# A change to a kernel

A Trainium2 kernel in raw Bass. Each change is traced through the code before it is run; then its result is given, and at the end why.

## The inputs

From the reference program:

~~~python
kernel_name = 'mk_recurrent_d2_jaxref_r8_475f19'
~~~

The reference program's inputs, by name, type and shape:

~~~text
L0_attn_hidden_states: float32 [8, 512, 128]
L0_attn_Wq: float32 [128, 256]
L0_attn_Wk: float32 [128, 256]
L0_attn_Wv: float32 [128, 128]
L0_attn_Wo: float32 [128, 128]
L0_ffn_w_gate: int32 [384, 128]
L0_ffn_w_up: int32 [384, 128]
L0_ffn_w_down: int32 [128, 384]
L1_attn_Wqa: float32 [128, 64]
L1_attn_Wqb: float32 [64, 128]
L1_attn_Wkva: float32 [128, 32]
L1_attn_Wkvb: float32 [32, 64]
L1_attn_Wout: float32 [128, 128]
L1_attn_bout: float32 [128]
L1_ffn_rms_w: float32 [128]
L1_ffn_gate_w: float32 [8, 128]
L1_ffn_W1: float32 [8, 128, 512]
L1_ffn_b1: float32 [8, 512]
L1_ffn_W2: float32 [8, 512, 128]
L1_ffn_b2: float32 [8, 128]
~~~

## The kernel

This version passes the check below. Parts that the changes do not touch are left out, as marked.

~~~python
from contextlib import ExitStack
import numpy as np
import concourse.bass as bass
import concourse.mybir as mybir
from concourse.alu_op_type import AluOpType as ALU
ACT = mybir.ActivationFunctionType
AX = mybir.AxisListType
F32 = mybir.dt.float32
BF16 = mybir.dt.bfloat16
I32 = mybir.dt.int32
P = 128
B, T, D = 8, 512, 128
NB = T // P
LN_EPS, ATT_EPS, RMS_EPS = 1e-5, 1e-5, 1e-6
H, FD, HD = 16, 16, 8
HID = 384
NC = HID // P
Q_SCALE = FD ** -0.5
INT_SCALE = float(np.float32(1.0 / 127.0))
GATE_TANH_SCALE, DOWN_SCALE = 0.5 * INT_SCALE, 0.5 * INT_SCALE ** 3
QUADS = H // 4
SLOTS = 10
RING = 4
GH = H // 2
PARTS = 6
Q_PART = (0, 0, 0, 1, 1, 2)
K_PART = (0, 1, 2, 0, 1, 0)
STACK_IN = 2 * PARTS * 16
KH = 4
QL, KVL = 64, 32
ROPE_BASE = 10000.0
HALF_ROWS = PARTS * HD
# ... lines 33 to 35 left out
E, FE = 8, 512
# ... lines 37 to 47 left out
TRING = 3
IN_RING = 5
ER = 2
SBUFS = 3
# ... lines 52 to 69 left out
PART1_AT, REST_AT, PARTS23_AT = (3, 5, 20, 24), (4, 6, 21, 25), (5, 12, 22, 26)
# ... lines 71 to 74 left out
CHOICE_STEPS, RANK_AT, PLACE_AT = (0, 1, 11, 12, 13, 14, 15, 16), 10, (14, 16, 18, 21)
LAST_CHOICE_STEPS, LAST_RANK_AT, LAST_PLACE_AT = (0, 1, 8, 9, 10, 11, 12, 13), 7, (11, 12, 13, 14)
# ... lines 77 to 90 left out
        if step in QK_AT:
# ... lines 92 to 95 left out
        if step in GATE_AT:
            out.append(("gate", t, GATE_AT.index(step)))
        if step in UP_AT:
# ... lines 99 to 117 left out
    for slot in range(SLOTS):
        for hh, jj, col in slot_parts(slot):
            if (hh, jj) == (h, j):
                return slot, col
EARLY = 2
Q_AT, V_AT = (5, 7, 9), 13
SUM_AT, PART1B_AT, SPLIT_AT, STACK_AT = (10, 11), (11, 12), (12, 21), 17
LATE_Q_AT, LATE_SUM_AT, LATE_STACK_AT = (16, 18, 21), (24, 25), 3
# ... lines 126 to 133 left out
def group_at(step):
    lo = first_bank(step - step % KH) % 2
    order = (0, 2, 1, 3) if lo else (2, 0, 3, 1)
# ... lines 137 to 187 left out
    for kind, after in (("tx", TX), ("th", TH), ("ty", TY)):
# ... lines 189 to 192 left out
    for step in range(STEPS):
# ... lines 194 to 205 left out
        self.sem, self.per = sem, per
    def after(self, b, k):
        return self.per * b + k + 1
def wait_for(eng, count, b, k):
    eng.wait_ge(count.sem, count.after(b, k))
class Region:
    def __init__(self, tensor, size):
        self.tensor, self.size, self.at = tensor, size, 0
    def restart(self):
        self.at = 0
# ... lines 216 to 226 left out
def program(nc, aps, out):
    with ExitStack() as ctx:
        sb = lambda name, shape, dt=F32: ctx.enter_context(nc.sbuf_tensor(name, shape, dt))
        sem = lambda name: ctx.enter_context(nc.semaphore(name))
# ... lines 231 to 233 left out
        rows = nc.dram_tensor("rows", (B * T, D), F32, kind="Internal").ap()
# ... lines 235 to 247 left out
        before = sb("before", [P, P])
        ones = sb("ones", [P, P])
        ident = sb("ident", [P, P])
# ... lines 251 to 273 left out
        mean_var = sb("mean_var", [P, 2, NB, 2])
        var_eps = sb("var_eps", [P, 2, NB])
        rstd = sb("rstd", [P, NB])
# ... lines 277 to 284 stand in the diff
        r_q = region("q_stack_probs", 4096)
        r_k = region("k_stack_tiles", 4096)
        r_v = region("v_ones_stack", 2048)
# ... lines 288 to 291 left out
        wqk_in = r_prep.take([D, 2, 2 * P])
        wqk = r_prep.take([D, 2, 2, P])
        wqk_first = r_prep.take([D, 2, P])
        w_int = r_prep.take([P, 2 * NC + NC, P], I32)
        w_rows = r_prep.take([P, 2 * NC + NC, P])
        rest = r_prep.take([P, 2, 2, T])
        xn = r_prep.take([P, NB, D])
        gate_up_T = r_ffn.take([D, 2 * NC, P], BF16)
        xn_parts = r_ffn.take([D, PARTS // 2, T], BF16)
        down_T = r_ffn.take([P, NC, D])
        gate_tanh = r_ffn.take([P, T])
        gate_silu = r_ffn.take([P, T])
        hidT = r_ffn.take([P, NC, T])
        f_tanh = r_ffn.take([P, T])
        squares = r_squares.take([P, 2, SLOTS, T])
        q_stack1 = r_q.take([P, H, T], BF16)
        k_stack1 = r_k.take([P, H, T], BF16)
        v_ones1 = r_v.take([P, NB, H, 32])
        parts = r_parts.take([P, 2, 3, 2, T], BF16)
# ... lines 311 to 322 left out
        q_stack = [r.take([P, GH, T], BF16) for r in (r_prep, r_ffn)]
# ... lines 324 to 360 left out
        ring = ctx.enter_context(nc.psum_tensor("ring_mr_pv", [P, RING, T], F32))
        av = ctx.enter_context(nc.psum_tensor("av_er", [P, 2, T], F32))
        misc = ctx.enter_context(nc.psum_tensor("misc", [P, MISC_BANKS, T], F32))
        mr, pv, er = ring, ring[:, MR], av
        assert MR == RING - 1 and ER == 2
        batch_in = [sem(f"batch_in{b}") for b in range(B)]
        wqk_sem = sem("wqk_in_done")
        w_sem = sem("w_in")
# ... lines 369 to 377 left out
        wqk_done = sem("wqk_done")
        w_scaled = sem("w_scaled")
        w_turned = sem("w_turned")
        w_copied = sem("w_copied")
# ... lines 382 to 389 left out
        part1_done = count("part1_done", 4)
        rest_done = count("rest_done", 4)
        part2_done = count("part2_done", 4)
        part3_done = count("part3_done", 4)
        v1_done = count("v1_done", 1)
        gate_tanh_done = count("gate_tanh_done", NC)
        gate_silu_done = count("gate_silu_done", NC)
        up_done = count("up_done", NC)
        f_tanh_done = count("f_tanh_done", 1)
# ... lines 399 to 405 stand in the diff
        av_done = count("av_done", QUADS)
        av_copied = count("av_copied", QUADS)
        den_done = count("den_done", QUADS)
# ... lines 409 to 474 left out
        read_by = {"xnT": xnT_done, "qk": rest_done, "gate": gate_silu_done, "up": up_done, "f": gate_done,
                   "v1": v1_done, "outT": o1_done, "oT1": oT1_done, "s1": sg_done, "xn2T": xn2T_done, "lg": choice, "rk": choice, "lt": lists_done,
                   "wT": wT_done, "wc": wc_done, "q": rope_mult, "v": v_done, "m": minus2_done, "o": o_done,
                   "oT": oT_done, "s": s_done, "tx": tileT_done, "th": pre_done, "ty": tile_done}
        def misc_bank_of(kind, b, k):
            return misc[:, MISC_AT[kind, b, k] % MISC_BANKS, :]
        def misc_wait(eng, kind, b, k):
            wait_for(eng, made[kind], b, k)
            return misc_bank_of(kind, b, k)
        def wait_read(eng, kind, b, k):
            wait_for(eng, read_by[kind], b, PER_READ.get(kind, k))
        def stacked(eng, b, g):
# ... lines 487 to 494 stand in the diff
            wait_for(eng, gate_done, B - 1, 0)
        block = ctx.enter_context(nc.Block())
        @block.sync
        def _(sp):
            def load_x(b):
                sp.dma_start(x_all[:, b], aps["L0_attn_hidden_states"][b].rearrange("(n p) d -> p n d", p=P))\
                    .then_inc(batch_in[b], 16)
            load = lambda dst, src: sp.dma_start(dst, src).then_inc(w_sem, 16)
            load2 = lambda dst, src: sp.dma_start(dst, src).then_inc(w2_sem, 16)
            load3 = lambda dst, src: sp.dma_start(dst, src).then_inc(experts_in, 16)
            load_x(0)
            sp.dma_start(wqk_in[:, 0], aps["L0_attn_Wq"]).then_inc(wqk_sem, 16)
            sp.dma_start(wqk_in[:, 1], aps["L0_attn_Wk"]).then_inc(wqk_sem, 16)
            load(w_int[:, 0:NC], aps["L0_ffn_w_gate"].rearrange("(c p) d -> p c d", p=P))
            load(w_int[:, NC:2 * NC], aps["L0_ffn_w_up"].rearrange("(c p) d -> p c d", p=P))
            load(w_int[:, 2 * NC:], aps["L0_ffn_w_down"].rearrange("d (c p) -> d c p", p=P))
# ... lines 511 to 513 left out
            def stack1(b, g, which):
                if b > 0:
                    wait_for(sp, scores1_done, b - 1, 2 * SLOTS * (g + 1) - 1)
                wait_for(sp, part3_done, b, 2 * g + 1)
                for i in which:
                    dst, order = ((q_stack1, Q_PART), (k_stack1, K_PART))[i]
# ... lines 520 to 531 stand in the diff
                load2(wqb_in[:], aps["L1_attn_Wqb"])
                load2(wkvb_in[QL:, :], aps["L1_attn_Wkvb"])
                load2(gate_in[:], aps["L1_ffn_gate_w"])
                load2(rms_w[:], aps["L1_ffn_rms_w"].rearrange("(d a) -> d a", a=1))
# ... lines 536 to 539 left out
            def fill():
                sp.wait_ge(nobody_done, 1)
                sp.dma_start(token_list.rearrange("(p c) a -> p (c a)", p=P), nobody).then_inc(filled, 16)
            def write_rows(b):
                wait_for(sp, rows_done, b, NB - 1)
                sp.dma_start(rows.rearrange("(b n p) d -> b p n d", n=NB, p=P)[b], row_out).then_inc(rows_written, 16)
            def load_experts():
                wait_for(sp, av_done, B - 1, QUADS - 1)
# ... lines 548 to 551 left out
                      .to_broadcast([P, E, D]))
                for e in range(E):
                    load3(experts[:, e, FE:2 * FE].rearrange("p (c d) -> p c d", c=EC),
# ... lines 555 to 562 stand in the diff
                if t == 0 and step == 10:
                    load_small()
                if step == 14 and 3 <= t + 3 < B:
# ... lines 566 to 574 left out
            def stack(b, n):
                k, s, r = n // 12, n % 12 // PARTS, n % PARTS
                if n == 0 and b < SBUFS:
                    sp.wait_ge(consts, b + 1)
                if n % 12 == 0:
                    wait_for(sp, part1b_done, b, k)
                    wait_for(sp, part3b_done, b, k)
                if n == 0 and b >= SBUFS:
                    wait_for(sp, scores_done, b - SBUFS, STEPS - 1)
                dst, src, rows, part = ((q_stack, q_parts, 64, Q_PART), (k_stack, k_parts, 16, K_PART))[k]
                row = 64 * s + HD * r
                sp.dma_start(dst[b % SBUFS][row:row + HD], src[rows * s:rows * s + rows, part[r]])\
                    .then_inc(stack_in.sem, 16)
            def max_rows(b, i):
                wait_for(sp, minus1_done, b, i)
                wait_for(sp, minus2_done, b, i)
                for part in range(2):
                    sp.dma_start(q_stack[b % SBUFS][MAX_ROW + part:P:64, :, P * i:P * i + P], minus_max[:, part, i])\
                        .then_inc(max_in[i].sem, 16)
            def fetch_weights(k):
                if k >= TRING:
                    wait_for(sp, tile_done, k - TRING, 0)
                expert = sp.value_load(tile_expert[0:1, k:k + 1], min_val=0, max_val=E - 1)
                sp.dma_start(w_tile[:, k % TRING], experts[:, expert, :]).then_inc(w_tile_in[k % TRING], 16)
            def load_y(b):
                if b == 0:
                    for i in range(IN_RING):
                        sp.wait_ge(tile_out_done[i], 16 * len(range(i, TILES, IN_RING)))
                    wait_for(sp, scores_done, B - 2, STEPS - 1)
                sp.dma_start(y[b], expert_out.rearrange("(b n p) d -> b p n d", n=NB, p=P)[b]).then_inc(batch_in[b], 16)
            def write_out(b):
                wait_for(sp, result_done, b, 0)
                sp.dma_start(out.rearrange("b (n p) d -> b p n d", p=P)[b], x_all[:, b]).then_inc(out_written, 16)
            def second_step(t, step):
# ... lines 609 to 611 left out
                at = STACK_AT if t + 2 < EARLY else LATE_STACK_AT
                if batch(t + 2) and at <= step < at + 12:
                    stack(t + 2, 2 * (step - at))
                    stack(t + 2, 2 * (step - at) + 1)
                if t == 0 and step == FETCH_FROM:
                    sp.wait_ge(table, TABLE_OPS)
                    sp.wait_ge(b1_ready, 1)
                    sp.wait_ge(experts_in, 12 * 16)
# ... lines 620 to 638 left out
            half = NB // 2
            for part in range(2):
                sp.wait_ge(last_done, part + 1)
                sp.dma_start(out.rearrange("b (n p) d -> b p n d", p=P)[B - 1][:, half * part:half * (part + 1)],
                             x_all[:, B - 1, half * part:half * (part + 1)]).then_inc(out_written, 16)
            sp.wait_ge(out_written, 16 * (B + 1))
        @block.tensor
        def _(pe):
            def take(kind, b, k):
                n = MISC_AT[kind, b, k]
                if n >= MISC_BANKS:
                    wait_read(pe, *MISC_USES[n - MISC_BANKS])
# ... lines 651 to 668 stand in the diff
                    wait_for(pe, masked1, b, 6 * c + 5)
                    if b > 0 or c >= 2:
                        wait_for(pe, av_copied, b, c - 2)
                    if c == 0:
# ... lines 673 to 678 stand in the diff
                                     squares[:, c % 2, slot, col:col + T - P * j],
                                     start=(j == 0), stop=(j == NB - 1), skip_group_check=True)
                if j == NB - 1:
                    last.then_inc(av_done.sem, 1)
            def turn_blocks(kind, b, k, source):
                bank = take(kind, b, k)
                for i in range(NB):
                    last = pe.transpose(bank[:, P * i:P * i + P], source(i), ident[:])
                last.then_inc(made[kind].sem, 1)
            def xn_cols(b):
                if b == 0:
                    pe.wait_ge(ident_done, 2)
                wait_for(pe, xn_done, b, NB - 1)
                turn_blocks("xnT", b, 0, lambda i: xn[:, i])
            def qk(b, k):
                i, g = QK[k]
                bank = take("qk", b, k)
# ... lines 696 to 714 stand in the diff
                    wait_for(pe, xn_split, b, 3)
                weights = gate_up_T[:, (NC if kind == "up" else 0) + u]
                for part in range(PARTS // 2):
                    last = pe.matmul(bank, weights, xn_parts[:, part], start=(part == 0), stop=(part == PARTS // 2 - 1))
                last.then_inc(made[kind].sem, 1)
            def down(b):
                bank = take("f", b, 0)
                wait_for(pe, up_done, b, NC - 1)
                for i in range(NB):
                    for u in range(NC):
                        last = pe.matmul(bank[:, P * i:P * i + P], hidT[:, u, P * i:P * i + P], down_T[:, u],
                                         start=(i == 0 and u == 0), stop=(u == NC - 1), skip_group_check=True)
# ... lines 727 to 732 stand in the diff
                last.then_inc(made["v1"].sem, 1)
            def out_rows(b, c):
                wait_for(pe, av_copied, b, c)
                turn_blocks("outT", b, c, lambda i: av_sb[:, P * i:P * i + P])
            def turn_o1(b):
                wait_for(pe, o1_done, b, QUADS - 1)
                turn_blocks("oT1", b, 0, lambda i: o_rows1[:, i])
            def project1(b):
                bank = take("s1", b, 0)
                wait_for(pe, oT1_done, b, 0)
                for i in range(NB):
                    last = pe.matmul(bank[:, P * i:P * i + P], oT1[:, P * i:P * i + P], wo[:], start=(i == 0),
                                     stop=True, skip_group_check=True)
                last.then_inc(made["s1"].sem, 1)
# ... lines 747 to 749 left out
            def turn_small():
                bank = take("wT", 0, 0)
                pe.wait_ge(w2_sem, W2_LOADS * 16)
                pe.transpose(bank[:, 0:E], gate_in[:], ident[0:E, 0:E])
                pe.transpose(bank[:, E:E + E * EC], b1_in[:], ident[0:E * EC, 0:E * EC])
                pe.transpose(bank[0:QL + KVL, P:P + D], wa[:], ident[:]).then_inc(made["wT"].sem, 1)
# ... lines 756 to 763 left out
            def route_logits(b):
# ... lines 765 to 767 left out
                for n in range(NB):
                    last = pe.matmul(bank[:, E * n:E * n + E], xn2T_all[:, b, P * n:P * n + P], gate_T[:],
                                     start=(n == 0), stop=True, skip_group_check=True)
                last.then_inc(made["lg"].sem, 1)
            def rank_tokens(b):
# ... lines 773 to 777 left out
                last = pe.matmul(bank[:, 0:NB * E], ones[:], cum[:, b % 2].rearrange("p n e -> p (n e)"), start=False,
                                 stop=True, skip_group_check=True)
                if b == B - 1:
                    last = pe.matmul(bank[:, NB * E:NB * E + E], ones[:], cum[:, B % 2, 0], start=False, stop=True,
                                     skip_group_check=True)
                last.then_inc(made["rk"].sem, 1)
            def first_step(t, step):
                if batch(t):
                    scores1(t, step)
                if step % SLOTS in ATTEND_AT:
# ... lines 788 to 794 stand in the diff
                        xn_cols(b)
                    elif kind == "qk":
                        qk(b, k)
# ... lines 798 to 805 left out
                    elif kind == "oT1":
# ... lines 807 to 830 left out
            def project_v(b):
                bank = take("v", b, 0)
                for i in range(NB):
                    last = pe.matmul(bank[:, 32 * i:32 * i + 32], xn2T_all[:, b, P * i:P * i + P],
                                     w_kv[:, 2 * KH * HD:], start=(i == 0), stop=True, skip_group_check=True)
                last.then_inc(made["v"].sem, 1)
            def max_scores(b, n):
# ... lines 838 to 845 left out
                else:
                    wait_for(pe, squares_done, B - 1, STEPS - RING + n)
                bank = mr[:, (MB * b + n) % MR, 0:heads * keys].rearrange("p (h k) -> p h k", h=heads)
                row = 64 * (h0 // GH)
# ... lines 850 to 854 left out
                for h in range(heads):
                    last = pe.matmul(bank[:, h, :],
# ... lines 857 to 859 left out
                last.then_inc(max_made.sem, 1)
            def turn_maxima(b, i):
                bank = take("m", b, i)
                wait_for(pe, max_done, b, last_bank(i))
                pe.transpose(bank[0:H, 0:P], maxima[:, i], ident[:]).then_inc(made["m"].sem, 1)
            def exp_scores(b, n):
# ... lines 866 to 872 left out
                h8, row = KH * (g % 2), 64 * (g // 2)
                rows = slice(row, row + HALF_ROWS + 2)
# ... lines 875 to 878 left out
            def weigh(b, u):
# ... lines 880 to 890 left out
                for g in range(KH):
                    last = pe.matmul(pv[32 * g:32 * g + 32, :], v_ones[b % SBUFS][:, j, g, :],
                                     probs[:, u % 2, g].rearrange("p h q -> p (h q)"), start=(j == 0), stop=(j == i),
                                     skip_group_check=True)
                last.then_inc(pv_unit.sem, 1)
            def turn_sums(b, i):
                bank = take("o", b, i)
                wait_for(pe, sums_done, b, i)
                for h in range(KH):
                    last = pe.transpose(bank[:, P * h:P * h + P], sums[:, h], ident[:])
                last.then_inc(made["o"].sem, 1)
# ... lines 902 to 904 left out
            def project_out(b):
# ... lines 906 to 909 left out
                for i in range(NB):
                    last = pe.matmul(bank[:, P * i:P * i + P], oT[:, P * i:P * i + P], w_out, start=(i == 0),
                                     stop=True, skip_group_check=True)
                last.then_inc(made["s"].sem, 1)
            def turn_lists():
                bank = take("lt", 0, 0)
                pe.wait_ge(lists_float, 1)
                pe.transpose(bank[:, 0:TILES], list_f, ident[0:TILES, 0:TILES]).then_inc(made["lt"].sem, 1)
            def tile_turn(k):
                bank = take("tx", k, 0)
                pe.wait_ge(tile_in_done[k % IN_RING], 16 * (k // IN_RING + 1))
                pe.transpose(bank[:, 0:P], tile_in[:, k % IN_RING, 0:D], ident[:]).then_inc(made["tx"].sem, 1)
            def tile_hidden(k):
# ... lines 923 to 925 left out
                for c in range(EC):
                    last = pe.matmul(bank[:, P * c:P * c + P], w_tile[:, k % TRING, P * c:P * c + P], tileT[:],
                                     start=(c == 0), stop=True, skip_group_check=True)
                last.then_inc(made["th"].sem, 1)
            def tile_back(k):
                bank = take("ty", k, 0)
                wait_for(pe, hid_done, k, 0)
                for c in range(EC):
                    last = pe.matmul(bank[:, 0:D], hid[:, c], w_tile[:, k % TRING, FE + D * c:FE + D * c + D],
                                     start=(c == 0), stop=(c == EC - 1))
                last.then_inc(made["ty"].sem, 1)
# ... lines 937 to 973 left out
        def _(act):
            def square(b, n):
                c, slot = divmod(n, SLOTS)
                wait_for(act, scores1_done, b, n)
                if slot == 0 and (b > 0 or c >= 2):
                    wait_for(act, av_done, b, c - 2)
                nc.scalar.activation(squares[:, c % 2, slot], ring[:, n % RING], ACT.Square)\
                    .then_inc(squares_done.sem, 1)
            def copy_xn(b):
# ... lines 983 to 986 left out
                nc.scalar.copy(xnT[:, b % 2], bank).then_inc(xnT_done.sem, 1)
            def part1(b, k):
                i, g = QK[k]
                bank = misc_wait(act, "qk", b, k)
# ... lines 991 to 1002 stand in the diff
                    wait_for(act, made["up"], b - 1, NC - 1)
                nc.scalar.copy(xn_parts[:, 0], xnT[:, b % 2]).then_inc(xn_split.sem, 1)
            def xn_part2(b):
                wait_for(act, xn_split, b, 1)
                nc.scalar.copy(xn_parts[:, 1], gate_tanh).then_inc(xn_split.sem, 1)
# ... lines 1008 to 1014 left out
            def copy_v1(b):
# ... lines 1016 to 1020 left out
                nc.scalar.copy(v_ones1[:, :, :, 0:HD], bank.rearrange("p (n h d) -> p n h d", n=NB, d=HD))\
# ... lines 1022 to 1027 left out
            def copy_o1(b):
                bank = misc_wait(act, "oT1", b, 0)
                nc.scalar.copy(oT1[:], bank).then_inc(oT1_done.sem, 1)
            def copy_post(b):
                bank = misc_wait(act, "xn2T", b, 0)
                nc.scalar.copy(xn2T_all[:, b], bank).then_inc(xn2T_done.sem, 1)
# ... lines 1034 to 1040 left out
            def take_results(t, step):
                if batch(t - 2) and step == EXP_AT:
                    exp_logits(t - 2)
                if batch(t + 1):
                    if step == XN_AT + 1:
# ... lines 1046 to 1053 stand in the diff
                    if step == SPLIT_XN_AT + 2:
                        xn_part2(t + 1)
                if batch(t):
# ... lines 1057 to 1067 left out
            def part1b(b, k):
# ... lines 1069 to 1071 left out
                dst, src = ((q_parts, roped), (k_parts, roped_k))[k]
                nc.scalar.copy(dst[:, 0], src[:, 0]).then_inc(part1b_done.sem, 1)
            def copy_v(b):
# ... lines 1075 to 1079 left out
                nc.scalar.copy(v_ones[b % SBUFS][:, :, :, 0:HD],
# ... lines 1081 to 1104 left out
            def copy_o(b):
                bank = misc_wait(act, "oT", b, 0)
                nc.scalar.copy(oT, bank).then_inc(oT_done.sem, 1)
# ... lines 1108 to 1139 left out
        def _(dve):
# ... lines 1141 to 1147 left out
            def normalise(b):
# ... lines 1149 to 1151 left out
                for i in range(NB):
                    nc.vector.tensor_scalar(xn[:, i], x_all[:, b, i], mean_var[:, 0, i, 0:1], rstd[:, i:i + 1],
                                            ALU.subtract, ALU.mult).then_inc(xn_done.sem, 1)
            def rest_of(b, k):
                i, g = QK[k]
                wait_for(dve, part1_done, b, k)
                if b > 0:
                    wait_for(dve, part3_done, b - 1, max(k, 1))
                nc.vector.tensor_tensor(rest[:, i, g], misc_bank_of("qk", b, k), parts[:, i, 0, g], ALU.subtract)\
                    .then_inc(rest_done.sem, 1)
            def split_first_keys():
                wait_for(dve, rest_done, 0, 1)
                wait_for(dve, part2_done, 0, 0)
                nc.vector.tensor_copy(parts[:, 1, 1, 0], rest[:, 1, 0]).then_inc(part2_done.sem, 1)
                wait_for(dve, part2_done, 0, 1)
# ... lines 1167 to 1178 stand in the diff
                        nc.vector.tensor_scalar(down_T[:, n - 2 * NC], src, DOWN_SCALE, None, ALU.mult).then_inc(w_copied, 1)
            def xn_rest(b):
                wait_for(dve, xn_split, b, 0)
                if b > 0:
                    wait_for(dve, gate_silu_done, b - 1, NC - 1)
                nc.vector.tensor_tensor(gate_tanh, xnT[:, b % 2], xn_parts[:, 0], ALU.subtract).then_inc(xn_split.sem, 1)
            def xn_part3(b):
                wait_for(dve, xn_split, b, 2)
                nc.vector.tensor_tensor(xn_parts[:, 2], gate_tanh, xn_parts[:, 1], ALU.subtract).then_inc(xn_split.sem, 1)
            def gated(b, u):
# ... lines 1189 to 1191 left out
                nc.vector.scalar_tensor_tensor(out=gate_silu, in0=gate_tanh, scalar=1.0, in1=misc_bank_of("gate", b, u),
                                               op0=ALU.add, op1=ALU.mult).then_inc(gate_silu_done.sem, 1)
            def times_up(b, u):
# ... lines 1195 to 1198 left out
                nc.vector.tensor_tensor(hidT[:, u], bank, gate_silu, ALU.mult).then_inc(up_done.sem, 1)
            def gate_f(b):
                bank = misc_bank_of("f", b, 0)
# ... lines 1202 to 1204 left out
                nc.vector.scalar_tensor_tensor(out=gate_all[:, b % 2], in0=f_tanh.rearrange("p (n d) -> p n d", n=NB),
                                               scalar=1.0, in1=bank.rearrange("p (n d) -> p n d", n=NB),
                                               op0=ALU.add, op1=ALU.mult).then_inc(gate_done.sem, 1)
            def copy_av(b, c):
# ... lines 1209 to 1211 left out
                nc.vector.tensor_copy(av_sb[:], av[:, c % 2]).then_inc(av_copied.sem, 1)
            def divide1(b, c):
# ... lines 1214 to 1218 left out
                if c == 0 and b > 0:
                    wait_for(dve, made["oT1"], b - 1, 0)
                for i in range(NB):
                    o = o_rows1[:, i, 32 * c:32 * c + 32].rearrange("p (h d) -> p h d", d=HD)
                    ins = nc.vector.tensor_tensor(o, bank[:, i, :, 0:HD],
                                                  rden1[:, i, :, None].to_broadcast([P, 4, HD]), ALU.mult)
                ins.then_inc(o1_done.sem, 1)
            def finish(b):
# ... lines 1227 to 1229 left out
                nc.vector.scalar_tensor_tensor(out=sg, in0=bank, scalar=0.5, in1=gate_all[:, b % 2],
                                               op0=ALU.mult, op1=ALU.mult).then_inc(sg_done.sem, 1)
# ... lines 1232 to 1250 left out
            def rows_of(b):
                wait_for(dve, rms_step, b, 4)
                for i in range(NB):
                    nc.vector.tensor_scalar(row_out[:, i], x_all[:, b, i], mean_var[:, 1, i, 0:1], rms[:, 4, i:i + 1],
                                            ALU.subtract, ALU.mult).then_inc(rows_done.sem, 1)
# ... lines 1256 to 1322 left out
            def table_rows():
                table_of(nc.vector.tensor_copy(my_number, token[:, 0:1]))
                table_of(nc.vector.tensor_scalar(my_over, ends[:, 1, 4:4 + E - 1], my_number, None, ALU.is_le))
                table_of(nc.vector.tensor_tensor(my_shift, my_over, room[:, 0:E - 1], ALU.mult))
# ... lines 1327 to 1334 left out
            def small_weights(which):
                dve.wait_ge(w2_sem, W2_LOADS * 16)
                q_of = wqb_in[:].rearrange("k (s h p e) -> k e s p h", s=2, h=GH, p=HD // 2, e=2)
                kv_of = wkvb_in[QL:].rearrange("k (s g p e v) -> k v e s p g", s=2, g=KH // 2, p=HD // 2, e=2, v=2)
                for swap in range(2) if which < 2 else ():
                    if swap != which:
                        continue
                    q_to = wqb[:, swap].rearrange("k (s p e h) -> k e s p h", s=2, e=2, h=GH)
# ... lines 1343 to 1357 left out
            def small_turned():
                bank = misc_wait(dve, "wT", 0, 0)
                nc.vector.tensor_scalar(gate_T[:], bank[:, 0:E], rms_w[:, 0:1], None, ALU.mult).then_inc(wT_done.sem, 1)
                nc.vector.tensor_copy(b1_T[:], bank[:, E:E + E * EC].rearrange("p (e c) -> p e c", c=EC))\
                    .then_inc(wT_done.sem, 1)
                nc.vector.tensor_copy(wa_T[:], bank[0:QL + KVL, P:P + D]).then_inc(wT_done.sem, 1)
            def keep_combined():
                bank = misc_wait(dve, "wc", 0, 0)
# ... lines 1366 to 1378 stand in the diff
                if batch(t):
                    if step == LAST_PART_AT:
                        xn_part3(t)
# ... lines 1382 to 1400 left out
                if t == 1 and step == 4:
                    dve.wait_ge(masks_done, 18)
                    nc.vector.tensor_scalar(eighths[:], number[:, 0:E], 1.0 / E, None, ALU.mult).then_inc(eighths_done, 1)
# ... lines 1404 to 1420 left out
                at = CHOICE_STEPS if t - 2 < B - 1 else LAST_CHOICE_STEPS
                if batch(t - 2) and step in at:
                    choose(t - 2, len(LOGIT_STEPS) + at.index(step))
# ... lines 1424 to 1426 left out
            def rope(b, k):
# ... lines 1428 to 1434 left out
                else:
                    for swap in range(2):
                        rows = slice(KH * HD * swap, KH * HD * (swap + 1))
# ... lines 1438 to 1479 left out
            def tile_hid(k):
# ... lines 1481 to 1483 left out
                nc.vector.scalar_tensor_tensor(out=hid, in0=pre_tanh, scalar=1.0, in1=pre, op0=ALU.add,
                                               op1=ALU.mult).then_inc(hid_done.sem, 1)
# ... lines 1486 to 1492 left out
            def combine(b):
                wait_for(dve, y_tanh_done, b, NB - 1)
                nc.vector.scalar_tensor_tensor(out=y_tanh[:, b], in0=y_tanh[:, b], scalar=1.0, in1=y[b], op0=ALU.add,
                                               op1=ALU.mult).then_inc(y_silu_done.sem, 1)
            def times_s(b):
                wait_for(dve, y_silu_done, b, 0)
                wait_for(dve, s_scaled, b, 0)
                nc.vector.tensor_tensor(y_tanh[:, b], y_tanh[:, b], xn2T_all[:, b].rearrange("p (n d) -> p n d", n=NB),
                                        ALU.mult).then_inc(gated_done.sem, 1)
# ... lines 1502 to 1513 left out
            def finish_last():
                b, half = B - 1, NB // 2
                bank = misc_wait(dve, "s", b, 0).rearrange("p (n d) -> p n d", n=NB)
                dve.wait_ge(last_ready, 3)
                for part in range(2):
                    rows_now = slice(half * part, half * (part + 1))
                    nc.vector.tensor_tensor(y_tanh[:, b, rows_now], bank[:, rows_now], y_tanh[:, b, rows_now], ALU.mult)\
                        .then_inc(last_ready, 1)
                    dve.wait_ge(last_ready, 4 + part)
                    nc.vector.tensor_tensor(x_all[:, b, rows_now], x_all[:, b, rows_now], y_tanh[:, b, rows_now], ALU.add)\
                        .then_inc(last_done, 1)
            def second_step(t, step):
# ... lines 1526 to 1561 left out
                        finish_last()
                for k in tiles_at(t, step, TM):
                    tile_hid(k)
# ... lines 1565 to 1570 stand in the diff
            factors = (Q_SCALE, 1.0)
            def order_weights(i, g):
                nc.vector.tensor_scalar(wqk[:, i, g].rearrange("d (f h) -> d h f", h=GH),
# ... lines 1574 to 1581 stand in the diff
            normalise(0)
            for i in range(2):
                order_weights(i, 0)
# ... lines 1585 to 1595 left out
        def _(pool):
# ... lines 1597 to 1604 left out
            def parts23(b, k):
# ... lines 1606 to 1609 left out
                g.tensor_scalar(parts[:, i, 1, grp], rest[:, i, grp], 1.0, 1.0, ALU.mult, ALU.mult)\
                    .then_inc(part2_done.sem, 1)
                wait_for(pool, part2_done, b, k)
                g.tensor_tensor(parts[:, i, 2, grp], rest[:, i, grp], parts[:, i, 1, grp], ALU.subtract)\
                    .then_inc(part3_done.sem, 1)
# ... lines 1615 to 1648 left out
            def add_up(b, n):
# ... lines 1650 to 1655 left out
                dst = cum[:, b % 2, n + 1] if n < NB - 1 else cum[:, 1 - b % 2, 0]
                g.tensor_tensor(dst, cum[:, b % 2, n], onehot[:, NB * b + n], ALU.add).then_inc(cum_step.sem, 1)
# ... lines 1658 to 1663 left out
            def second_masks(n):
# ... lines 1665 to 1667 left out
                if n < 2:
                    rows = slice(64 * n, 64 * n + 64)
# ... lines 1670 to 1679 left out
                elif n == 2:
                    wait_for(pool, part3_done, 1, 3)
                    for tile_row in range(2):
                        rows = slice(64 * tile_row, 64 * tile_row + 64)
# ... lines 1684 to 1693 left out
            def first_step(t, step):
# ... lines 1695 to 1710 left out
                at = PLACE_AT if t - 2 < B - 1 else LAST_PLACE_AT
# ... lines 1712 to 1739 left out
            def rope_sum(b, k):
                dst = (roped, roped_k)[k]
                wait_for(pool, rope_mult, b, 1 + k)
                g.tensor_tensor(dst[:, 0], dst[:, 0], dst[:, 1], ALU.add).then_inc(rope_add.sem, 1)
            def split(b, k):
                dst, to = ((roped, q_parts), (roped_k, k_parts))[k]
# ... lines 1746 to 1841 left out
    both = np.stack([np.repeat(cos, 2, axis=0), np.stack([-sin, sin], axis=1).reshape(HD, T)], axis=1)
# ... lines 1843 to 1855 left out
~~~

## The check

Each version is built for the chip and then run in the instruction-level simulator with its race detector on. The run must end, and the outputs must be finite and agree with the reference within bounds. A version can fail by a data race, a semaphore race, a deadlock, NaN or inf, wrong values, a read of memory that it has not written, or a refusal by the build. The simulator fills memory that was never written with NaN and refuses most reads of bytes that still belong to an earlier tile.

## Change 1, to the kernel above

~~~diff
--- before.py
+++ after.py
@@ -277,8 +277,11 @@
         av_sb = sb("av_sb", [P, T])
         den = sb("den", [P, NB, 4])
         rden1 = sb("rden1", [P, NB, 4])
+        head_of = sb("head_of", [P, 2])
         o_rows1 = sb("o_rows1", [P, NB, D])
         oT1 = sb("oT1", [P, T])
+        first_q = av_sb[0:64]
+        first_k = [oT1[0:64], o_rows1.rearrange("p n d -> p (n d)")[0:64]]
         r_prep = region("prep_project", 6656)
         r_ffn = region("ffn_stack", 4608)
         r_squares = region("squares_experts", 10240)
@@ -399,7 +402,9 @@
         gate_done = count("gate_done", 1)
         xn_split = count("xn_split", 4)
         stack1_in = [count(f"stack1_in{g}", STACK_IN) for g in range(2)]
-        first_in = [sem(f"first_in{half}") for half in range(2)]
+        first_in = sem("first_in")
+        first_heads = sem("first_heads")
+        head_of_done = sem("head_of_done")
         scores1_done = count("scores1_done", STEPS)
         squares_done = count("squares_done", STEPS)
         masked1 = count("masked1", QUADS * 6)
@@ -487,8 +492,9 @@
             if b > 0 or g > 0:
                 wait_for(eng, stack1_in[g], b - 1 if g == 0 else b, STACK_IN - 1)
             else:
-                for half in range(2):
-                    eng.wait_ge(first_in[half], STACK_IN)
+                eng.wait_ge(first_in, STACK_IN)
+        def turned_weights(n):
+            return av[:, n // NB % 2, P * (n % NB):P * (n % NB) + P]
         def prep_over(eng):
             wait_for(eng, part3_done, B - 1, 3)
         def ffn_over(eng):
@@ -520,12 +526,11 @@
                     for r, part in enumerate(order):
                         sp.dma_start(dst[FD * r:FD * r + FD, GH * g:GH * g + GH, :], parts[:, i, part, g, :])\
                             .then_inc(stack1_in[g].sem, 16)
-            def stack_first_queries():
-                wait_for(sp, part3_done, 0, 0)
-                for half in range(2):
-                    for r, part in enumerate(Q_PART):
-                        sp.dma_start(q_stack1[FD * r:FD * r + FD, 4 * half:4 * half + 4, :],
-                                     parts[64 * half:64 * half + 64, 0, part, 0, :]).then_inc(first_in[half], 16)
+            def stack_first_heads():
+                for i, (dst, order) in enumerate(((q_stack1, Q_PART), (k_stack1, K_PART))):
+                    wait_for(sp, part3_done, 0, i)
+                    for r, part in enumerate(order):
+                        sp.dma_start(dst[FD * r:FD * r + FD, 4:GH, :], parts[64:128, i, part, 0, :]).then_inc(first_in, 16)
             def load_small():
                 load2(wa[:, 0:QL], aps["L1_attn_Wqa"])
                 load2(wa[:, QL:], aps["L1_attn_Wkva"])
@@ -555,8 +560,8 @@
                           aps["L1_ffn_W2"][e].rearrange("(c p) d -> p c d", p=P))
             def first_step(t, step):
                 if t == -1 and step == 8:
-                    stack_first_queries()
-                if t == -1 and step == 9:
+                    stack_first_heads()
+                if t == -1 and step == 7:
                     load_x(2)
                 if step == 0 and batch(t):
                     stack1(t, 1, (0, 1))
@@ -651,18 +656,23 @@
                 return misc_bank_of(kind, b, k)
             def scores1(b, n):
                 c, slot = divmod(n, SLOTS)
-                if slot == 0 and c < 2 and b == 0:
-                    pe.wait_ge(first_in[c], STACK_IN)
+                if slot == 0 and c == 0 and b == 0:
+                    pe.wait_ge(first_heads, 3)
+                elif slot == 0 and c == 1 and b == 0:
+                    pe.wait_ge(first_in, STACK_IN)
                 elif slot == 0 and c % 2 == 0:
                     stacked(pe, b, c // 2)
                 if STEPS * b + n >= RING:
                     wait_for(pe, squares_done, b, n - RING)
-                else:
-                    pe.wait_ge(w_copied, 3 * NC)
                 for hh, j, col in slot_parts(slot):
                     h, w = 4 * c + hh, T - P * j
-                    last = pe.matmul(ring[:, n % RING, col:col + w], k_stack1[0:PARTS * FD, h, P * j:P * j + P],
-                                     q_stack1[0:PARTS * FD, h, P * j:T], start=True, stop=True)
+                    rows = slice(32 * (hh // 2), 32 * (hh // 2) + 32)
+                    if b == 0 and c == 0:
+                        last = pe.matmul(ring[:, n % RING, col:col + w], first_k[hh % 2][rows, P * j:P * j + P],
+                                         first_q[rows, P * j:T], start=True, stop=True)
+                    else:
+                        last = pe.matmul(ring[:, n % RING, col:col + w], k_stack1[0:PARTS * FD, h, P * j:P * j + P],
+                                         q_stack1[0:PARTS * FD, h, P * j:T], start=True, stop=True)
                 last.then_inc(scores1_done.sem, 1)
             def attend(b, c, j):
                 if j == 0:
@@ -673,6 +683,7 @@
                         wait_for(pe, v1_done, b, 0)
                         if b == 0:
                             pe.wait_ge(v_ones1_done, 2)
+                            pe.wait_ge(w_copied, 3 * NC)
                 for hh in range(4):
                     slot, col = slot_of(hh, j)
                     last = pe.matmul(av[32 * hh:32 * hh + 32, c % 2, P * j:T], v_ones1[:, j, 4 * c + hh, :],
@@ -696,19 +707,17 @@
                 if k == 0:
                     wait_for(pe, xnT_done, b, 0)
                     if b == 0:
-                        pe.wait_ge(wqk_done, 4)
+                        pe.wait_ge(wqk_done, 6)
                     elif b == 1:
-                        pe.wait_ge(wqk_done, 6)
+                        pe.wait_ge(wqk_done, 8)
                 weights = wqk_first[:, i] if b == 0 and g == 0 else wqk[:, i, g]
                 pe.matmul(bank, weights, xnT[:, b % 2], start=True, stop=True).then_inc(made["qk"].sem, 1)
             def turn_weights():
                 pe.wait_ge(w_scaled, 1)
                 for n in range(3 * NC):
-                    if n >= RING:
-                        pe.wait_ge(w_copied, n - RING + 1)
-                    pe.transpose(ring[:, n % RING, 0:P], w_rows[:, n], ident[:]).then_inc(w_turned, 1)
-                pe.wait_ge(w_copied, 3 * NC)
-                pe.wait_ge(w_sem, 5 * 16)
+                    if n >= 2 * NB:
+                        pe.wait_ge(w_copied, n - 2 * NB + 1)
+                    pe.transpose(turned_weights(n), w_rows[:, n], ident[:]).then_inc(w_turned, 1)
             def gate_up(kind, b, u):
                 bank = take(kind, b, u)
                 if kind == "gate" and u == 0:
@@ -727,6 +736,8 @@
                 last.then_inc(made["f"].sem, 1)
             def values(b):
                 bank = take("v1", b, 0)
+                if b == 0:
+                    pe.wait_ge(w_sem, 5 * 16)
                 for i in range(NB):
                     last = pe.matmul(bank[:, P * i:P * i + P], xnT[:, b % 2, P * i:P * i + P], wv[:], start=(i == 0),
                                      stop=True, skip_group_check=True)
@@ -788,7 +799,7 @@
                     b, c = quad_of(t, step, 1)
                     if batch(b):
                         attend(b, c, ATTEND_AT.index(step % SLOTS))
-                if t == -1 and step == 9:
+                if t == 0 and step == 4:
                     turn_weights()
                 for kind, b, k in first_events(t, step):
                     if kind == "xnT":
@@ -991,12 +1002,8 @@
                 if b > 0:
                     stacked(act, b - 1, g)
                 nc.scalar.copy(parts[:, i, 0, g], bank).then_inc(part1_done.sem, 1)
-            def stack_first_keys():
-                wait_for(act, part3_done, 0, 1)
-                for half in range(2):
-                    for r, part in enumerate(K_PART):
-                        act.dma_start(k_stack1[FD * r:FD * r + FD, 4 * half:4 * half + 4, :],
-                                      parts[64 * half:64 * half + 64, 1, part, 0, :]).then_inc(first_in[half], 16)
+            def keep_first_queries():
+                nc.scalar.copy(first_q, misc_bank_of("qk", 0, 0)[0:64]).then_inc(first_heads, 1)
             def xn_part1(b):
                 wait_for(act, xnT_done, b, 0)
                 if b > 0:
@@ -1046,8 +1053,8 @@
                         copy_xn(t + 1)
                     if step in PART1_AT:
                         part1(t + 1, PART1_AT.index(step))
-                    if t == -1 and step == 8:
-                        stack_first_keys()
+                    if t == -1 and step == PART1_AT[0]:
+                        keep_first_queries()
                 if batch(t + 1):
                     if step == SPLIT_XN_AT:
                         xn_part1(t + 1)
@@ -1167,12 +1174,17 @@
                 wait_for(dve, part3_done, 0, 0)
                 nc.vector.tensor_tensor(parts[:, 1, 2, 0], rest[:, 1, 0], parts[:, 1, 1, 0], ALU.subtract)\
                     .then_inc(part3_done.sem, 1)
+            def keep_first_keys():
+                dve.wait_ge(head_of_done, 6)
+                for odd in range(2):
+                    nc.vector.tensor_scalar(first_k[odd], misc_bank_of("qk", 0, 1)[0:64], head_of[0:64, odd:odd + 1], None,
+                                            ALU.mult).then_inc(first_heads, 1)
             def ffn_weights():
                 dve.wait_ge(w_sem, 5 * 16)
                 nc.vector.tensor_copy(w_rows, w_int).then_inc(w_scaled, 1)
                 for n in range(3 * NC):
                     dve.wait_ge(w_turned, n + 1)
-                    src = ring[:, n % RING, 0:P]
+                    src = turned_weights(n)
                     if n < 2 * NC:
                         nc.vector.tensor_copy(gate_up_T[:, n], src).then_inc(w_copied, 1)
                     else:
@@ -1366,13 +1378,14 @@
                 nc.vector.tensor_copy(w_q[:], bank[:, 0:2 * P].rearrange("d (s c) -> d s c", s=2)).then_inc(wc_done.sem, 1)
                 nc.vector.tensor_copy(w_kv[:], bank[:, 2 * P:2 * P + 3 * KH * HD]).then_inc(wc_done.sem, 1)
             def first_step(t, step):
-                if t == -1 and step == 9:
+                if t == 0 and step == 4:
                     ffn_weights()
                 if batch(t + 1):
                     if step in REST_AT:
                         rest_of(t + 1, REST_AT.index(step))
                     if t == -1 and step == REST_AT[1]:
                         split_first_keys()
+                        keep_first_keys()
                 if batch(t + 1):
                     if step == SPLIT_XN_AT + 1:
                         xn_rest(t + 1)
@@ -1565,6 +1578,12 @@
                 for b, i in sums_at(t, step):
                     copy_sums(b, i)
             nc.vector.memset(minus_half[:], -0.5).then_inc(half_done, 1)
+            for odd in range(2):
+                nc.vector.memset(head_of[:, odd:odd + 1], float(odd)).then_inc(head_of_done, 1)
+            dve.wait_ge(head_of_done, 2)
+            for odd in range(2):
+                for row in (0, 32):
+                    nc.vector.memset(head_of[row:row + FD, odd:odd + 1], 1.0 - odd).then_inc(head_of_done, 1)
             norm_stats(0)
             nc.vector.memset(v_ones1, 0.0).then_inc(v_ones1_done, 1)
             dve.wait_ge(wqk_sem, 32)
@@ -1574,8 +1593,10 @@
                                         wqk_in[:, i, P * g:P * g + P].rearrange("d (h f) -> d h f", f=FD),
                                         factors[i], None, ALU.mult).then_inc(wqk_done, 1)
             for i in range(2):
-                nc.vector.tensor_scalar(wqk_first[:, i].rearrange("d (a f h) -> d a h f", a=2, h=4),
-                                        wqk_in[:, i, 0:P].rearrange("d (a h f) -> d a h f", a=2, f=FD),
+                nc.vector.tensor_scalar(wqk_first[:, i, 0:64], wqk_in[:, i, 0:64], factors[i], None, ALU.mult)\
+                    .then_inc(wqk_done, 1)
+                nc.vector.tensor_scalar(wqk_first[:, i, 64:P].rearrange("d (f h) -> d h f", h=4),
+                                        wqk_in[:, i, 64:P].rearrange("d (h f) -> d h f", f=FD),
                                         factors[i], None, ALU.mult).then_inc(wqk_done, 1)
             for i in range(2):
                 order_weights(i, 1)
~~~

### Trace

1. Hunks in order.
   - New SBUF `head_of` [P,2]; `first_q` aliases `av_sb[0:64]`; `first_k` aliases `oT1[0:64]` and `o_rows1[0:64]`.
   - Semaphores: `first_in` becomes one, and `first_heads` and `head_of_done` are new.
   - `stacked` waits once; `turned_weights(n)` names 128-column pieces of `av`'s two banks.
   - SP: `stack_first_heads` replaces `stack_first_queries`; `load_x(2)` moves from step 9 to 7.
   - PE: `scores1` gets new waits and a quad 0 path; `attend` and `values` gain waits; `qk` counts change to 6 and 8; `turn_weights` moves to t=0 step 4 and into `av`.
   - ACT: `stack_first_keys` goes and `keep_first_queries` comes.
   - DVE: `keep_first_keys`, the moved `ffn_weights`, the `head_of` memsets and the split `wqk_first`.

2. `head_of` space: 2 fp32 are 8 bytes per partition, growth too small to sum. The aliases cost nothing.

3. `head_of` contents. Two memsets over all rows write 0.0 to column 0 and 1.0 to column 1, raising `head_of_done` to 2. After `wait_ge(head_of_done, 2)`, rows 0:16 and 32:48 get `1.0 - odd`: column 0 becomes 1, column 1 becomes 0. There are four such memsets, so the count reaches 6, and `keep_first_keys` waits for 6. Column 0 selects rows 0-15 and 32-47; column 1 selects 16-31 and 48-63. Start partitions are 0 and 32. All of it lies on DVE, whose same-engine hazards are covered by these waits.

4. `wqk_first` layout. Columns 0:64 are copied unpermuted, so output row 16h+f is head h, for heads 0-3. Columns 64:128 go to `(f h)` with h=4, so row 64+4f+(h-4). In the new stack, `parts[64:128, i, part, 0, :]` goes to `dst[FD*r:FD*r+FD, 4:GH, :]`: 64 source rows in (f,h) order against 16 partitions by 4 heads, matching the old half 1 order. Heads 4-7 are served.

5. `wqk_done` counts. Before: 2 `wqk_first` instructions, then `order_weights(i, 1)` for two i, total 4 for b=0; then `order_weights(i, 0)` makes 6. Now 4 + 2 = 6, and the later two make 8. `qk` waits 6 and 8, which agrees.

6. Scores of quad 0. `rows = slice(32*(hh//2), ...+32)`: hh=0,1 take rows 0-31, hh=2,3 rows 32-63. `first_k[hh%2]` zeroes the other head in the pair, so the 32-row contraction gives one head's product. For hh=0: `first_k[0]` rows 0-15 nonzero, head 0. For hh=3: `first_k[1]` rows 48-63, head 3. Both operands start at the same partition, 0 or 32. The operands are fp32 with K=32, legal row tiles. fp32 is not less precise than the split bf16 sum.

7. Row tiles and banks: could matmuls from row tiles 0 and 32 land in one PSUM bank? The PSUM page of the Trainium skill states that two TensorE writes from different row tiles of one tiling mode into one bank × quadrant raise a collision, and software must keep them apart. A slot may hold several parts from `slot_parts`, whose body is left out. T - P*j widths are 512, 384, 256, 128; four heads total 5120 columns over 10 slots of 512, so slots are full. Width 512 fills four slots, 384+128 four and 256+256 two. The 256 pair must hold two heads' j=2; the 384+128 slots could pair either the same or different heads. If the two 256 parts are heads 0,1 and 2,3 they share a row tile. The pairing is not printed. Does the simulator check TensorE against itself? Its race detector reports accesses that nothing orders. This stays an open point.

8. Who writes `first_q` and `first_k` first? ACT's `keep_first_queries` copies rows 0:64 of the "qk" 0 bank at step `PART1_AT[0]`, 3, after `part1` in the same engine, which performed `misc_wait(act, "qk", 0, 0)`. DVE's `keep_first_keys` reads bank "qk" 0,1 after `rest_of(0, 1)`, which waited `part1_done` and thus the matmul. Three increments of `first_heads` arrive: 1 + 2; PE waits 3.

9. Bank reuse: may PE overwrite those misc banks while these copies still read? `read_by["qk"]` is `rest_done`. Bank (0,0) is reusable once `rest_done` reaches 1, raised by DVE after `part1_done` 1. ACT's `keep_first_queries` follows `part1` in order but nothing makes the successor wait for it. The same holds for DVE's keys: `rest_done` 2 fires before `keep_first_keys`, behind `split_first_keys`, which waits for Pool. The successor in that bank is the event `MISC_BANKS` uses later. PSUM has 8 banks; ring takes 4 and `av` 2, so `MISC_BANKS` is 2. Use order at t=-1: xnT is use 0, qk0 use 1, qk1 use 2, and so on if nothing else intervenes. Use 3 takes qk0's bank, use 4 qk1's bank.

10. Which events are these? `PART1_AT` is (3, 5, 20, 24), so the third qk matmul comes near step 19 or 20. `qk` for k=2 would be use 3 unless xnT of another batch or a "gate" intervenes. Is there an order from `keep_first_queries` to PE before then? ACT's own queue: PE's use 3 waits `rest_done` 1 for (0,0), which ACT's copy does not precede. Does PE meanwhile wait on something later from ACT or DVE? At t=-1 `batch(t)` is false, so `scores1` does not run, and the `first_heads` wait belongs to t=0. `qk(0, 2)` waits only `take`, since its `k == 0` waits are not repeated. Its own consumer is ACT, but the write comes before that.

11. For keys: use 4, `qk(0, 3)` by the same count, waits `wait_read` of use 2, `rest_done` 2, which precedes `keep_first_keys` on DVE. But `take` of `qk(0,3)` follows on PE only `qk(0,2)`, whose own waits are `rest_done` 1. `rest_done` 2 is raised before `split_first_keys`, which waits `part3_done` from Pool; `keep_first_keys` then reads the bank with no later event PE awaits. Could an intervening event change the use? If "xnT" of batch 1 or a "v1"/"gate" use fell between, it would wait the same `read_by` of the older use, so in `take` the overwriter changes name only. In `take`, any use two places on waits only the `rest_done` count.
   The alternative that closes it: an overwriter whose own later wait covers the copies. "gate" u=0 waits `xn_split` 4 (ACT and DVE in-order steps), but `take` and its waits all precede the matmul, and `SPLIT_XN_AT` after step 6 would put `xn_rest` behind `keep_first_keys` on DVE and `xn_part1` behind `keep_first_queries` on ACT. So if gate 0 preceded, in PE order, the overwrite, both copies would be ordered. The event list and `SPLIT_XN_AT` are left out. With `PART1_AT` entries 20 and 24, the two later qk events lie far after; the gate events of batch 0 belong to t=0 (`xn_part3(t)` runs under `batch(t)`), hence after.

12. Which use comes third at t=-1? xnT(0), qk 0, qk 1, qk 2, qk 3; `values` is for t≥0 or late. `qk(0,2)` therefore overwrites qk0's bank, waiting `rest_done` 1. DVE's `rest_of(0,0)` waits `part1_done` 1 only, while ACT's extra read runs alongside. `qk(0,2)` is also behind `qk(0,1)`, whose take waits xnT's reader `xnT_done`. No wait names `first_heads`.

13. Does another chain help? `wqk_done` 6 is early. `xn_split`'s only PE wait is in gate. So the order holds by step timing alone, which the race detector does not accept, unless `PER_READ` or an unseen line in `take` intervenes; `take` is printed up to its `wait_read`, and the two or so lines that name `read_by` give `rest_done`.

14. Other places. `av` reuse: `attend` of b=0 waits `w_copied` 9 before its first write, so the weight transposes are read. `turned_weights` 8 reuses bank 0 after `w_copied` 1, and piece 0 only; DVE copies piece 1 of bank 0 while PE writes piece 0 for n=8. That is one bank with PE writing and DVE reading. Likewise n=1's transpose goes to bank 0 while DVE reads piece 0: DVE waits only `w_turned` n+1, and PE runs 8 transposes with no wait. The earlier code used a different bank, `ring[:, n % RING]`, for every n up to 3. Now transposes 0-3 share bank 0, all quadrants. The PSUM page says TensorE writing and VectorE reading one bank × quadrant at once is a collision, and disjoint columns do not save it. DVE's read of n=0 after `w_turned` 1 meets PE's transpose 1 with nothing ordering it.

15. Aliases later: `av_sb` is first written by `copy_av(0,0)` after quad 0 attends, behind its scores; `o_rows1` by `divide1` and `oT1` by `copy_o1` come later still.

16. Forecast: step 14 stands on printed lines and holds on every schedule: PE writes pieces 1-3 of `av` bank 0 while DVE may read piece 0. Steps 9-13 add a possible second unordered pair in the misc banks. Both are races, of which the bank conflict is the firmer.

Verdict before the run: it fails with a data race (chance of passing: 21 in 100).

### Result

The version failed with a data race.

~~~text
PsumBankConflict: PSUM bank conflict (core 0): DVE READ(misc) and the earlier Activation READ(misc) both use PSUM bank 7, partitions 0-31, and nothing orders them: the earlier instruction is Activation instruction #3 and engine DVE is only synchronized with Activation instructions through #2.
Prior Instruction I-7550 : ACT TensorCopy out=[dt.float32@av_sb_set:[[512, 64], [1, 512]]] in=[dt.float32@misc_set+512:[[1024, 64], [1, 512]]]  update:S[first_heads]++1
Current Instruction I-9754 : DVE TensorTensor wait:S[part1_done]>=1 out=[dt.float32@prep_project_set+3584:[[6656, 128], [1, 512]]] in=[dt.float32@misc_set+512:[[1024, 128], [1, 512]], dt.bfloat16@parts_rows_set:[[6144, 128], [1, 512]]] op=AluOpType.subtract  update:S[rest_done]++1
~~~

## Trying a fix

The message names two reads of PSUM bank 7, which holds "qk" (0, 0). Activation's I-7550 is `keep_first_queries`, which raises `first_heads`; DVE's I-9754 is `rest_of(0, 0)`, which waits only for `part1_done` 1, raised one ACT instruction earlier. The change added the copy behind `part1` without a DVE wait. `rest_of(0, 0)` must wait for `first_heads` 1; its `rest_done` then also covers the copy for the next PE writer. `keep_first_keys` has the matching slip: it reads its bank after `rest_done` 2 has released it, so it belongs before `rest_of(0, 1)`, behind `part1_done` 2. `turned_weights` puts transposes 0 to 3 in one `av` bank while DVE reads piece 0. Alternating banks, with `w_copied` at n - 1 before transpose n, keeps the engines apart.

~~~diff
--- before.py
+++ after.py
@@ -495,5 +495,5 @@
                 eng.wait_ge(first_in, STACK_IN)
         def turned_weights(n):
-            return av[:, n // NB % 2, P * (n % NB):P * (n % NB) + P]
+            return av[:, n % 2, 0:P]
         def prep_over(eng):
             wait_for(eng, part3_done, B - 1, 3)
@@ -716,6 +716,6 @@
                 pe.wait_ge(w_scaled, 1)
                 for n in range(3 * NC):
-                    if n >= 2 * NB:
-                        pe.wait_ge(w_copied, n - 2 * NB + 1)
+                    if n >= 2:
+                        pe.wait_ge(w_copied, n - 1)
                     pe.transpose(turned_weights(n), w_rows[:, n], ident[:]).then_inc(w_turned, 1)
             def gate_up(kind, b, u):
@@ -1163,4 +1163,6 @@
                 i, g = QK[k]
                 wait_for(dve, part1_done, b, k)
+                if b == 0 and k == 0:
+                    dve.wait_ge(first_heads, 1)
                 if b > 0:
                     wait_for(dve, part3_done, b - 1, max(k, 1))
@@ -1177,4 +1179,5 @@
             def keep_first_keys():
                 dve.wait_ge(head_of_done, 6)
+                wait_for(dve, part1_done, 0, 1)
                 for odd in range(2):
                     nc.vector.tensor_scalar(first_k[odd], misc_bank_of("qk", 0, 1)[0:64], head_of[0:64, odd:odd + 1], None,
@@ -1382,9 +1385,10 @@
                     ffn_weights()
                 if batch(t + 1):
+                    if t == -1 and step == REST_AT[1]:
+                        keep_first_keys()
                     if step in REST_AT:
                         rest_of(t + 1, REST_AT.index(step))
                     if t == -1 and step == REST_AT[1]:
                         split_first_keys()
-                        keep_first_keys()
                 if batch(t + 1):
                     if step == SPLIT_XN_AT + 1:
~~~

ACT's copy needs nothing from DVE's later work, so the new wait adds no cycle, and both `rest_done` counts now follow every read of their banks. The transposes and copies form a two-bank handshake: transpose n needs copy n - 2 only. No space is added. What remains rests on left-out lines: whether the first gate matmul follows the moved weight copies, and whether one score slot mixes row tiles. Chance of passing: 72 in 100.

The patched version passed the check.

The run confirms that the patched version passes the check; it was not run on a chip. The `first_heads` wait cures the reported pair. The earlier key copies and the alternating `av` banks were not run alone, so the run does not show that the check needs either; by the code each closes a missing order. The print also leaves open whether one quad 0 score slot mixes row tiles 0 and 32: `slot_parts` is left out, and on a chip queue order alone does not keep such writes to one bank apart. Given up are the overlap of ACT's copy with `rest_of(0, 0)` and PE's lead of up to eight transposes, now two. Issuing the query copy on DVE, behind `part1_done` 1 and before `rest_of(0, 0)`, would also order those reads and keep `rest_done` 1 behind both.

## Why change 1 failed

The rule comes from the message and from the PSUM page of the Trainium skill: ScalarE and VectorE on one bank and quadrant at once conflict, reads against reads included. Before the change `part1` was ACT's one printed read of that bank, and its own increment was what `rest_of` waited for.

On a chip the two reads can overlap; the page measured `PSUM_COLLISION` and wrong data for ScalarE-read with VectorE-read. Harm is therefore possible, not only a checker objection.

The trace in hindsight. Right outcome, wrong pair. The trace led with step 14, the `av` bank shared by transposes and copies, and ranked it firmer. The reported pair is ACT's read against DVE's read of the "qk" (0, 0) bank. Step 12 came closest: "while ACT's extra read runs alongside" names both reads, yet pursues only PE's overwrite.

Step 14's pair was real in the code, since DVE waited `w_turned` n+1 while PE ran on; the run stopped without showing it. The patched version alternates the banks and waits for `w_copied` n - 1. The missing order of steps 9 to 13 is closed there too: `rest_of(0, 0)` waits for the query copy, and the key copies precede `rest_of(0, 1)`. Neither was seen as a fault in a run.

Steps 7 and 10 to 13 rested on left-out lines.

To carry over. When a change adds a second reader of a PSUM bank on another engine, check that every access to the same bank and quadrant from another engine, reads included, is ordered before the new read or after it. An access that comes after needs a wait that covers the new instruction, on its own increment or on a later one ordered behind it; an older increment from the same engine does not cover it.
